# A change to a kernel

A Trainium2 kernel in raw Bass. Each change is traced through the code before it is run; then its result is given, and at the end why.

## The inputs

The reference program's inputs, by name, type and shape:

~~~text
x: float32 [3125, 48]
src: int32 [103125]
dst: int32 [103125]
edge_attr_40: float32 [103125, 40]
edge_weight: float32 [103125]
node_type_119: int32 [3125]
node_vec: float32 [3125]
L1_gnn_W1: float32 [48, 40]
L1_gnn_b1: float32 [48]
L1_gnn_W2: float32 [48, 48]
L1_gnn_b2: float32 [48]
L1_gnn_emb: float32 [119, 32]
L1_gnn_adaptW: float32 [32, 32]
L1_gnn_gamma: float32 [48]
L1_gnn_beta: float32 [48]
~~~

## The kernel

This version passes the check below. Parts that the changes do not touch are left out, as marked.

~~~python
import numpy as np
import concourse.bass as bass
import concourse.mybir as mybir
from contextlib import ExitStack
F32 = mybir.dt.float32
F16 = mybir.dt.float16
BF16 = mybir.dt.bfloat16
F8 = mybir.dt.float8e4
I32 = mybir.dt.int32
ALU = mybir.AluOpType
ACT = mybir.ActivationFunctionType
AX = mybir.AxisListType
NODES, EDGES, FEAT, RBF, TYPES, EMB = 3125, 103125, 48, 40, 119, 32
L = 125
NB = NODES // L
LANES = 128
BATCH = 5
RING = 3
TURNS = 54
CHUNKS = BATCH * RING * TURNS
SLACK = CHUNKS * LANES - EDGES
BE = BATCH * LANES
# ... lines 23 to 30 stand in the diff
DUMP = CHUNKS - EDGES // LANES
GROUP = 4
GROUPS = BLOCK // GROUP
ALL = NB * GROUPS
PAIRS = BLOCK // 2
PAIR_G = GROUP // 2
CAP = OWN * LANES
LAG = 6
# ... lines 39 to 49 stand in the diff
KEYW = 2 + REC
TW = FEAT + 1 + EMB
GW = TW + EMB
AW = FEAT + 1
MAGIC = 12582912.0
LN_EPS = 1e-5
TINY = 1e-8
def batch_of(it, k):
    return 3 * (it - LAG) + k
def groups_of(it, k):
    n = 2 * batch_of(it, k)
    return n, (1 if isinstance(n, int) and n == ALL - 1 else 2)
# ... lines 62 to 67 stand in the diff
    if not (isinstance(count, int) and count <= 0):
        engine.wait_ge(semaphore, count)
def build(nc, src_col, dst_col, src_row, dst_row, weight, attr_t, x, node_type, mult,
          w1t, b1, w2t, b2, emb, emb_t, adapt_t, gamma, beta, out):
    ctx = ExitStack()
    with ctx:
        def sb(name, shape, dt=F32):
            return ctx.enter_context(nc.sbuf_tensor(name, shape, dt))
        def sem(name):
            return ctx.enter_context(nc.semaphore(name))
        def dram(name, shape, dt=F32):
            return nc.dram_tensor(name, shape, dt, kind="Internal").ap()
        records = dram("records", ((OVER_AT + OVER) * LANES, REC))
        bucket_dram = dram("bucket_dram", (CHUNKS * LANES,), F16)
        sblk_dram = dram("sblk_dram", (CHUNKS * LANES,), F16)
        ends_dram = dram("ends_dram", (NB * NB,))
        over_dram = dram("over_dram", (OCOLS * L, 4), I32)
        adj_dram = dram("adj_dram", (LANES, ALL * PAIR_G * LANES), BF16)
        hot_dram = dram("hot_dram", (LANES, ALL * GROUP * LANES), BF16)
        turned_dram = dram("turned_dram", (LANES, ALL * GROUP * LANES), BF16)
        emb_dram = dram("emb_dram", (TYPES, 2 * EMB))
        iota_l = sb("iota_l", [128, LANES], BF16)
        iota_g = sb("iota_g", [128, LANES, GROUP], BF16)
        iota_nb = sb("iota_nb", [128, NB], BF16)
        lane = sb("lane", [128, 1])
        earlier = sb("earlier", [LANES, LANES], BF16)
        ident = sb("ident", [128, 128], BF16)
# ... lines 95 to 97 left out
        none = sb("none", [LANES, LANES], BF16)
        ones_l = sb("ones_l", [LANES, NB])
        chunk_no = sb("chunk_no", [LANES, CHUNKS], F16)
# ... lines 101 to 108 left out
        keys_or_work = sb("keys_or_work", [LANES, 2 * NB * TW])
        ends_b = keys_or_work[0:L, 0:NB * NB]
        past = keys_or_work[0:L, NB * NB:2 * NB * NB]
        key_i = keys_or_work[:, 0:2 * CHUNKS].bitcast(I32).rearrange("p (k t) -> p k t", k=2)
        krow_i = keys_or_work[:, 2 * CHUNKS:4 * CHUNKS].bitcast(I32).rearrange("p (k t) -> p k t", k=2)
# ... lines 114 to 130 left out
        meta = meta_or_parts[:, :].rearrange("p (t i) -> p t i", i=3)
# ... lines 132 to 134 left out
        room = room_or_got[:, :].rearrange("p (t i) -> p t i", i=4)
# ... lines 136 to 139 left out
        def got_room(words):
            at = got_at[0]
# ... lines 142 to 148 left out
        row16 = sb("row16", [LANES, 2, CHUNKS], F16)
        late_p = sb("late_p", [LANES, 1])
        late_no = sb("late_no", [NB, 1])
        count_sb = sb("count_sb", [NB, 4, NB])
        over_sb = sb("over_sb", [NB, NB])
# ... lines 154 to 159 left out
        blank = sb("blank", [128, BLOCK // 2, REC])
# ... lines 161 to 177 left out
        group_of = sb("group_of", [L, BATCH])
        fold = sb("fold", [L, NB])
        counted = sb("counted", [L, BATCH, NB])
        folded = sb("folded", [L, NB])
        pos_r = sb("pos_r", [LANES, 2 * RING, BATCH], I32)
# ... lines 183 to 187 left out
        n1 = sb("n1", [L, 4, NB])
        dinv = sb("dinv", [L, NB])
# ... lines 190 to 198 stand in the diff
            used[0] += words
            assert used[0] <= arena_words
            view = arena[0:rows, at:at + words]
# ... lines 202 to 207 left out
        o_rec = carve(LANES, REC)
# ... lines 209 to 220 left out
        def bank(b, rows, cols, at=0):
# ... lines 222 to 228 left out
        pair_ps = bank(3, L, L)
        total_ps = bank(5, NB, NB)
        rowpre_ps = bank(6, NB, 1)
        many_ps = bank(6, 1, 1, 8)
        late_ps = bank(6, NB, 1, 16)
# ... lines 234 to 241 stand in the diff
            rest_made prod_made added over_summed acc_step step late_made late_done
            ostep dstep root_arg root_done parts_made hot_made adj_done adj_copied turn_done turn_copied col_done many_made ends_in
            ends_stored otab_made otab_stored over_blank over_in over_hot over_counts over_adj over_used
            over_turn over_turned over_got over_got_copied over_ad over_msg over_split over_part msg_made
# ... lines 246 to 251 stand in the diff
        hot_stored = [sem(f"hot_stored{k}") for k in range(RING)]
        adj_stored = [sem(f"adj_stored{k}") for k in range(RING)]
        turned_stored = [sem(f"turned_stored{k}") for k in range(RING)]
        col_in = [sem(f"col_in{k}") for k in range(COLS)]
        recs_in = [sem(f"recs_in{u}") for u in range(BUFS)]
        block = ctx.enter_context(nc.Block())
        HEAD = LAG + 2
        def turns(engine, body):
            for it in range(HEAD):
                for k in range(RING):
                    body(it, k, it % 2, it // 2)
            with engine.Fori(0, (TURNS - HEAD) // 2) as i:
                for half in range(2):
                    for k in range(RING):
# ... lines 266 to 271 stand in the diff
        def shadowed(it, k, back):
            jt, jk = batches_before(it, k, back)
            return (jt, jk) if not isinstance(jt, int) or jt >= LAG else None
        TAIL = [(it, k) for it in range(TURNS, LAG + TURNS_G) for k in range(RING) if 2 * batch_of(it, k) < ALL]
# ... lines 276 to 279 left out
        def overflowing(engine):
            engine.wait_ge(S["many_made"], 2)
            return engine.If(engine.value_load(many_i[0:1, 0:1], min_val=0, max_val=OVER) > 0)
# ... lines 283 to 302 left out
        def _(sp):
            sp.dma_start(key_i[:, 0, :], src_col).then_inc(S["keys_in"], 16)
            sp.dma_start(key_i[:, 1, :], dst_col).then_inc(S["keys_in"], 16)
            sp.dma_start(krow_i[:, 0, :], src_row).then_inc(S["rows_in"], 16)
            sp.dma_start(krow_i[:, 1, :], dst_row).then_inc(S["rows_in"], 16)
            sp.dma_start(embt_sb[:, :], emb_t).then_inc(S["small_in"], 16)
            sp.dma_start(adapt_sb[:, :], adapt_t).then_inc(S["small_in"], 16)
            sp.dma_start(embtab[:, 0:EMB], emb).then_inc(S["small_in"], 16)
            sp.wait_ge(S["pads_made"], 4)
            for i in range(2):
                sp.dma_start(w1t_sb[i * SET2:i * SET2 + RBF, i * SET2:i * SET2 + FEAT], w1t).then_inc(S["small_in"], 16)
                sp.dma_start(b1_sb[i * SET2:i * SET2 + FEAT, :], b1).then_inc(S["small_in"], 16)
                sp.dma_start(w2b_sb[i * SET2:i * SET2 + FEAT, i * FEAT:(i + 1) * FEAT], w2t).then_inc(S["small_in"], 16)
                sp.dma_start(w2b_sb[SET2 + FEAT:SET2 + FEAT + 1, i * FEAT:(i + 1) * FEAT], b2).then_inc(S["small_in"], 16)
            sp.dma_start(w_sb[:, :], weight).then_inc(S["weight_in"], 16)
            sp.dma_start(x_sb[:, :, :], x.rearrange("(b p) f -> p b f", p=L)).then_inc(S["nodes_in"], 16)
            sp.dma_start(type_sb[:, :], node_type).then_inc(S["nodes_in"], 16)
            sp.dma_start(mult_sb[:, :], mult).then_inc(S["nodes_in"], 16)
            sp.dma_start(gamma_sb[:, :], gamma.to_broadcast([L, FEAT])).then_inc(S["gemb_in"], 16)
# ... lines 322 to 328 stand in the diff
            bucket_row = bucket_dram.rearrange("(a e) -> a e", a=1)
            sblk_row = sblk_dram.rearrange("(a e) -> a e", a=1)
            by_pair = records[0:SLOTS * LANES, :].rearrange("(q l s) c -> l q (s c)", l=LANES, s=2)
            def load_batch(k, e0):
                sp.dma_start(attr_r[0:RBF, k, :], attr_t[:, bass.ds(e0, WIDE)]).then_inc(batch_in[k], 16)
                sp.dma_start(attr_r[SET2:SET2 + RBF, k, 0:BE - WIDE], attr_t[:, bass.ds(e0 + WIDE, BE - WIDE)]).then_inc(batch_in[k], 16)
                sp.dma_start(brow_r[:, k, :], bucket_row[:, bass.ds(e0, BE)].to_broadcast([LANES, BE])).then_inc(batch_in[k], 16)
                sp.dma_start(srow_r[:, k, :], sblk_row[:, bass.ds(e0, BE)].to_broadcast([NB, BE])).then_inc(batch_in[k], 16)
            def hold(semaphore, count):
                wait(sp, semaphore, count)
                if not isinstance(count, int):
                    sp.nop(nofuse=True)
            def load_keys(it, odd, times):
                pairs = TURN_G * PAIR_G
                if isinstance(it, int):
                    pairs = min(pairs, ALL * PAIR_G - (it - LAG) * pairs)
# ... lines 345 to 348 left out
                sp.dma_start(kspan[:, odd, 0:pairs, :], by_pair[:, bass.ds((it - LAG) * TURN_G * PAIR_G, pairs), FEAT + 1:2 * REC]).then_inc(kspan_in[odd], 16)
# ... lines 350 to 374 left out
            def load_col(j, slot, use):
                last = (GROUPS * (j + 1) - 1) // 2
# ... lines 377 to 399 left out
            def load_over(layer):
                def load(o, n):
                    sp.wait_ge(S["over_used"], n + 1)
                    sp.nop(nofuse=True)
                    sp.dma_start(o_rec, records[bass.ds((o + OVER_AT) * LANES, LANES), :]).then_inc(S["over_in"], 16)
                    sp.dma_start(o_offs[0:1, :], over_dram[bass.ds(o, 1), :]).then_inc(S["over_in"], 16)
                if layer == 0:
                    sp.sem_inc(S["over_used"], 1)
                over_slots(sp, layer, load)
                with overflowing(sp):
                    sp.wait_ge(S["over_used"], 1 + (layer + 1) * OVER)
                    sp.wait_ge(S["over_in"], 32 * (layer + 1) * OVER)
# ... lines 412 to 418 left out
            def load_group(n):
                u = n % BUFS
                wait(sp, S["part_used"], n - BUFS + 1)
                sp.dma_start(rec_s[:, u, :, :].rearrange("p (q s) c -> p q (s c)", s=2),
                             by_pair[:, n * PAIR_G:(n + 1) * PAIR_G, :]).then_inc(recs_in[u], 16)
# ... lines 424 to 433 left out
        def _(pool):
            made = S["const_made"]
            nc.gpsimd.iota(iota_g[:, :, :], [[1, LANES], [0, GROUP]], base=0, channel_multiplier=0,
                           allow_small_or_imprecise_dtypes=True).then_inc(made, 1)
            for tile, pattern, mul in ((iota_l, [[1, LANES]], 0), (iota_nb, [[1, NB]], 0), (lane, [[0, 1]], 1)):
                nc.gpsimd.iota(tile[:, :], pattern, base=0, channel_multiplier=mul,
# ... lines 440 to 446 stand in the diff
                                              (before_nb, ALU.is_gt, 0.0, 1, -1), (diag_cap, ALU.not_equal, float(CAP), -1, 1)):
                nc.gpsimd.affine_select(out=tile[:, :], in_=tile[:, :], compare_op=op, fill=fill, base=0,
# ... lines 449 to 455 stand in the diff
                    rows = min(BLOCK // 2, OVER - q * (BLOCK // 2))
                    at = (OVER_AT + q * (BLOCK // 2)) * LANES
                    pool.dma_start(records[at:at + rows * LANES, :].rearrange("(p r) c -> p r c", p=LANES),
                                   blank[:, 0:rows, :]).then_inc(S["over_blank"], 16)
                pool.dma_start(ends_dram.rearrange("(s d) -> s d", d=NB), ends_sb[:, :]).then_inc(S["ends_stored"], 16)
                pool.wait_ge(S["ends_stored"], 16)
                pool.dma_start(ends_b, ends_dram.rearrange("(a e) -> a e", a=1).to_broadcast([L, NB * NB])).then_inc(S["ends_in"], 16)
                pool.wait_ge(S["otab_made"], 1)
                pool.dma_start(over_dram.rearrange("(c p) k -> p c k", p=L), otab_i[:, :, :]).then_inc(S["otab_stored"], 16)
                pool.wait_ge(S["otab_stored"], 16)
# ... lines 466 to 471 stand in the diff
                pool.nop(nofuse=True)
                for c in range(BATCH):
                    pool.indirect_dma_start(records, bass.IndirectOffsetOnAxis(ap=pos_r[:, r, c:c + 1], axis=0),
                                            rec_r[:, r, c, :], None).then_inc(stored[r], 16)
            turns(pool, store_batch)
            pool.wait_ge(S["nodes_in"], 48)
            pool.wait_ge(S["embtab_stored"], 16)
            for b in range(NB):
                pool.indirect_dma_start(nemb[:, b, :], None, emb_dram,
                                        bass.IndirectOffsetOnAxis(ap=type_sb[:, b:b + 1], axis=0)).then_inc(S["emb_gathered"], 16)
            def multiply(n):
                u = n % 4
                pool.wait_ge(S["got_copied"], n + 1)
                wait(pool, S["added"], n - 3)
                nc.gpsimd.tensor_tensor(prod[:, u, :, :], got[:, u, :, 0:EMB], got[:, u, :, EMB:2 * EMB], ALU.mult).then_inc(S["prod_made"], 1)
            def split_last(n):
                u = n % 4
                pool.wait_ge(S["mid_made"], n + 1)
                nc.gpsimd.tensor_tensor(part[:, u, :, 2, :], rest[:, n % 2, :, :], part[:, u, :, 1, :], ALU.subtract).then_inc(S["part_made"], 1)
# ... lines 491 to 496 left out
            def split_over(o, n):
# ... lines 498 to 502 left out
                nc.gpsimd.tensor_tensor(rest[:, 0, 0, :], o_msg, hi, ALU.subtract).then_inc(done, 1)
# ... lines 504 to 507 left out
                nc.gpsimd.tensor_tensor(lo, rest[:, 0, 0, :], mid, ALU.subtract).then_inc(S["over_part"], 1)
                pool.wait_ge(S["over_part"], o + 1)
            over_slots(pool, 2, split_over)
        @block.scalar
# ... lines 512 to 520 stand in the diff
            act.wait_ge(S["small_in"], 16 * 11)
            act.wait_ge(S["meta_made"], 3)
            def shadow(it, k):
                n, of = groups_of(it, k)
                act.wait_ge(S["adj_done"], n + of)
                wait(act, adj_stored[k], 16 * (it - LAG))
                nc.scalar.activation(adj_s[:, k, 0:of * PAIR_G, :], counts_ps[:, 0:of * PAIR_G, :], ACT.Copy).then_inc(S["adj_copied"], 1)
                wait(act, turned_stored[k], 16 * (it - LAG))
# ... lines 529 to 531 left out
                    nc.scalar.activation(turned_s[:, k, p, :], turned_ps(p), ACT.Copy, saturate=False).then_inc(S["turn_copied"], 1)
            def sort_step(it, k, odd, times):
# ... lines 534 to 539 stand in the diff
                nc.scalar.activation(hid_r[0:SET2 + FEAT, k, :], hid_ps, ACT.Silu, bias=b1_sb[:, :]).then_inc(S["silu_done"], 1)
                of = shadowed(it, k, 1)
                if of:
                    shadow(*of)
            def put_gates(it, k, odd, times):
                m, r = it * RING + k, odd * RING + k
                act.wait_ge(S["gate_done"], m + 1)
                wait(act, stored[r], 16 * BATCH * times)
# ... lines 548 to 598 left out
        def _(pe):
            pe.wait_ge(S["small_in"], 16 * 11)
            nc.tensor.matmul(embw_ps, embt_sb[:, :], adapt_sb[:, :], start=True, stop=True).then_inc(S["embw_done"], 1)
            pe.wait_ge(S["const_made"], 17)
            for ps in (pair_ps, seen_ps.rearrange("p c b -> p (c b)"), deg_ps):
# ... lines 604 to 619 stand in the diff
            nc.tensor.matmul(total_ps, fold[:, :], folded[:, :], start=True, stop=True).then_inc(S["total_done"], 1)
            pe.wait_ge(S["rowtot_made"], 1)
            nc.tensor.matmul(rowpre_ps, before_nb[:, :], count_sb[:, 3, NB - 1:NB], start=True, stop=True).then_inc(S["rowpre_done"], 1)
            nc.tensor.matmul(many_ps, count_sb[:, 3, NB - 1:NB], ones_nb[:, 0:1], start=True, stop=True).then_inc(S["rowpre_done"], 1)
            pe.wait_ge(S["over_halved"], 1)
            pe.wait_ge(S["many_made"], 2)
            def sort_step(it, k):
                m = it * RING + k
                chunk = m * BATCH
                def count(c, lo, hi):
                    return nc.tensor.matmul(seen_ps[:, lo:hi, :], blk(src_hot, chunk + c),
                                            dst_hot[:, bass.ds(chunk + c, 1), :].to_broadcast([LANES, hi - lo, NB]),
                                            start=False, stop=False, skip_group_check=True)
                for c in range(BATCH - 1):
                    last = count(c, c + 1, BATCH)
                last.then_inc(S["seen_done"], 1)
# ... lines 636 to 638 left out
                wait(pe, S["silu_done"], m)
# ... lines 640 to 647 left out
                for c in range(BATCH):
                    for part_of in range(2):
                        last = nc.tensor.matmul(found_ps[:, c, :, :], srct_r[:, k, c * LANES:(c + 1) * LANES], seen_r[:, k, c, part_of, :, :],
# ... lines 651 to 656 left out
            def gates(m, k):
                pe.wait_ge(S["silu_done"], m + 1)
                wait(pe, S["gate_put"], BATCH * m)
                for j in range(HALF):
                    last = nc.tensor.matmul(gate_ps[:, j, :, :], hid_r[:, k, j * LANES:(j + 1) * LANES], w2b_sb[:, :],
                                            start=True, stop=True, skip_group_check=True)
                last.then_inc(S["gate_done"], 1)
            def degrees(m, k):
                pe.wait_ge(S["slane_made"], m + 1)
                for c in range(BATCH):
                    last = nc.tensor.matmul(deg_ps, slane_r[:, k, c, :], blk(src_hot, m * BATCH + c),
                                            start=False, stop=False, skip_group_check=True)
                last.then_inc(S["deg_done"], 1)
            def shadow(it, k):
# ... lines 671 to 673 left out
                for p in range(of):
                    for t in range(GROUP):
                        last = nc.tensor.matmul(counts_ps[:, PAIR_G * p + t // 2, :], hot[:, 2 * k + p, 1, :, t], hot[:, 2 * k + p, 0, :, t],
# ... lines 677 to 679 left out
                for p in range(of):
                    turned = turned_ps(p).rearrange("p (a s l) -> p a s l", a=2, s=GROUP)
                    for a in range(2):
                        for t in range(GROUP):
                            last = nc.tensor.transpose(turned[:, a, t, :], hot[:, 2 * k + p, a, :, t], ident[:, :])
# ... lines 685 to 703 left out
            def column(layer, i):
# ... lines 705 to 709 left out
                for q in range(PAIRS):
# ... lines 711 to 714 left out
                    last = nc.tensor.matmul(sums[:, FEAT:2 * FEAT], col_r[0:L, slot, q, :], y3[:, j * 3 * FEAT + 2 * FEAT:(j + 1) * 3 * FEAT],
# ... lines 716 to 729 left out
            for layer in range(2):
# ... lines 731 to 735 left out
                def over_step(o, n):
                    pe.wait_ge(S["over_hot"], n + 1)
                    nc.tensor.matmul(bank(5, LANES, LANES), o_hot[:, 1, :], o_hot[:, 0, :], start=True, stop=True,
                                     skip_group_check=True).then_inc(S["over_counts"], 1)
# ... lines 740 to 746 left out
            def gather(n):
# ... lines 748 to 750 left out
                for t in range(GROUP):
# ... lines 752 to 755 left out
                    for p in range(3):
                        last = nc.tensor.matmul(got_ps(n)[:, t, TW:GW], hot_t[0:L, u, 0, t, :], s3[:, p, b * EMB:(b + 1) * EMB],
                                                start=(p == 0), stop=(p == 2), skip_group_check=True)
                last.then_inc(S["got_done"], 1)
            def scatter(n):
                u, v = n % BUFS, n % 4
                pe.wait_ge(S["part_made"], n + 1)
                for t in range(GROUP):
# ... lines 764 to 766 left out
                    last = nc.tensor.matmul(sums[:, AW:2 * AW], hot_s[:, u, :, t], part[:, v, t, 2, :],
# ... lines 768 to 774 left out
            def over_step(o, n):
                pe.wait_ge(S["over_hot"], n + 1)
                turned = bank(5, LANES, LANES).bitcast(BF16).rearrange("p (a l) -> p a l", a=2)
                for a in range(2):
                    last = nc.tensor.transpose(turned[:, a, :], o_hot[:, a, :], ident[:, :])
# ... lines 780 to 785 left out
                for j in range(3):
                    last = nc.tensor.matmul(bank(6, LANES, EMB, TW), o_hot_t[0:L, 0, :], s3[:, j, bass.ds(s_at, EMB)],
# ... lines 788 to 790 left out
                nc.tensor.matmul(over_sums(AW), o_hot[:, 0, :], o_part[:, :, :],
                                 start=True, stop=True, skip_group_check=True).then_inc(S["over_summed"], 1)
            over_slots(pe, 2, over_step)
        @block.vector
        def _(dve):
            steps = [0]
            def link(ins):
                steps[0] += 1
                ins.then_inc(S["step"], 1)
                dve.wait_ge(S["step"], steps[0])
            osteps = [0]
            def olink(ins):
                osteps[0] += 1
                ins.then_inc(S["ostep"], 1)
                dve.wait_ge(S["ostep"], osteps[0])
            V = nc.vector
            for tile in (w1t_sb[:, :], b1_sb[:, :], w2b_sb[:, :], attr_r[:, :, :]):
                V.memset(tile, 0.0).then_inc(S["pads_made"], 1)
# ... lines 809 to 858 stand in the diff
            link(V.tensor_tensor(f[2], f[0], f[1], ALU.subtract))
            link(V.tensor_scalar(f[3], f[2], -1.0, 0.5, ALU.mult, ALU.min))
            link(V.scalar_tensor_tensor(f[1], f[2], 0.5, f[3], ALU.min, ALU.max))
            V.tensor_scalar(f[0], f[1], -2.0 * float(np.pi), float(np.pi) / 2, ALU.mult, ALU.add).then_inc(S["cut_arg"], 1)
            dve.wait_ge(S["cut_done"], 1)
            link(V.tensor_scalar(f[2], f[1], 0.5, 0.5, ALU.mult, ALU.add))
# ... lines 865 to 872 stand in the diff
            edges_n, room_n, slots_n, run_n = [count_sb[:, i, :] for i in range(4)]
            link(V.tensor_copy(edges_n, total_ps))
            dve.wait_ge(S["late_done"], 1)
            link(V.tensor_scalar(late_no[:, :], late_ps, 0.5, None, ALU.is_lt))
            link(V.tensor_scalar(room_n, diag_cap[:, :], float(CAP), late_no[:, 0:1], ALU.add, ALU.mult))
            link(V.tensor_tensor(slots_n, edges_n, room_n, ALU.subtract))
            link(V.tensor_scalar(slots_n, slots_n, (LANES - 1) / 2.0, 1.0 / LANES, ALU.add, ALU.mult))
            link(V.tensor_scalar(slots_n, slots_n, MAGIC, MAGIC, ALU.add, ALU.subtract))
            link(V.tensor_scalar(slots_n, slots_n, 0.0, None, ALU.max))
            V.tensor_tensor_scan(run_n, ones_nb[:, :], slots_n, 0.0, ALU.mult, ALU.add).then_inc(S["rowtot_made"], 1)
            dve.wait_ge(S["rowpre_done"], 2)
            dve.wait_ge(S["rowtot_made"], 1)
            link(V.tensor_tensor(over_sb[:, :], run_n, slots_n, ALU.subtract))
            link(V.tensor_scalar(over_sb[:, :], over_sb[:, :], rowpre_ps, float(OVER_AT), ALU.add, ALU.add))
            link(V.tensor_scalar(over_sb[:, :], over_sb[:, :], float(LANES), None, ALU.mult))
            V.tensor_tensor(over_sb[:, :], over_sb[:, :], room_n, ALU.subtract).then_inc(S["over_made"], 1)
            dve.wait_ge(S["over_made"], 1)
            over_at = [seen_r[:, :, :, i, 1, :].rearrange("p k c b -> p (k c) b") for i in range(2)]
            over_all = over_sb[:, :].rearrange("p (a b) -> p a b", a=1).to_broadcast([NB, RING * BATCH, NB])
            link(V.tensor_copy(over_at[0], over_all))
            V.tensor_tensor(over_at[1], over_all, over_at[0], ALU.subtract).then_inc(S["over_halved"], 1)
            V.tensor_scalar(ends_sb[:, :], run_n, rowpre_ps, None, ALU.add).then_inc(S["many_made"], 1)
            V.tensor_copy(many_i[:, :], many_ps).then_inc(S["many_made"], 1)
            with overflowing(dve):
                dve.wait_ge(S["ends_in"], 16)
                numb, srcb, dstb, work = [otab[:, i, :] for i in range(4)]
# ... lines 899 to 904 left out
                for i, (which, width) in enumerate(((dstb, 3 * FEAT), (dstb, TW), (srcb, EMB), (srcb, AW))):
                    last = V.tensor_scalar(otab_i[:, :, i], which, float(width), None, ALU.mult)
                last.then_inc(S["otab_made"], 1)
            def sort_step(it, k, odd, times, front=True, back=True):
# ... lines 909 to 913 left out
                _, rank, over, beyond, first, extra, at = [calc[:, i, :] for i in range(7)]
# ... lines 915 to 918 left out
                def lanes_and_rank(c):
                    if front:
                        ins = V.tensor_scalar(slane_r[:, k, c, :], iota_l[:, :], rec_r[:, r, c, FEAT + 1:FEAT + 2], None, ALU.is_equal)
# ... lines 922 to 928 left out
                    V.tensor_copy(room_r[:, k, :, :], room[:, bass.ds(chunk, BATCH), :]).then_inc(S["room_put"], 1)
# ... lines 930 to 948 left out
                    V.tensor_tensor(seen_r[:, k, :, 1, 0, :], seen_ps, seen_r[:, k, :, 0, 0, :], ALU.subtract).then_inc(S["seen_low"], 1)
# ... lines 950 to 1135 left out
            dve.wait_ge(S["gemb_in"], 32)
            for op, row in ((ALU.mult, gamma_sb), (ALU.add, beta_sb)):
                link(V.tensor_tensor(t_a[:, :, :], t_a[:, :, :], row[:, :].rearrange("p (a f) -> p a f", a=1).to_broadcast([L, NB, FEAT]), op))
# ... lines 1139 to 1142 left out
def kernel(x, src, dst, edge_attr_40, edge_weight, node_type_119, node_vec, L1_gnn_W1, L1_gnn_b1, L1_gnn_W2,
           L1_gnn_b2, L1_gnn_emb, L1_gnn_adaptW, L1_gnn_gamma, L1_gnn_beta):
    import concourse.bacc as _bacc
    from concourse.bass_utils import run_bass_kernel_spmd as _run
# ... lines 1147 to 1153 stand in the diff
        ("src_col", by_chunk(src)),
        ("dst_col", by_chunk(dst)),
        ("src_row", src.reshape(LANES, CHUNKS)),
        ("dst_row", dst.reshape(LANES, CHUNKS)),
        ("weight", by_chunk(more(np.asarray(edge_weight), np.zeros(SLACK)))),
        ("attr_t", attr.T),
        ("x", x),
        ("node_type", np.asarray(node_type_119).reshape(NB, L).T),
        ("mult", np.asarray(node_vec).reshape(NB, L).T),
        ("w1t", np.asarray(L1_gnn_W1).T),
# ... lines 1164 to 1174 left out
    for name, a in rows:
        a = np.ascontiguousarray(a)
        arrays[name] = a
        args.append(nc.dram_tensor(name, a.shape, mybir.dt.from_np(a.dtype), kind="ExternalInput").ap())
    for i, (shape, dtype) in enumerate(_OUTS):
        args.append(nc.dram_tensor(f"out_{i}", shape, mybir.dt.from_np(np.dtype(dtype)), kind="ExternalOutput").ap())
# ... lines 1181 to 1183 left out
~~~

## The check

Each version is built for the chip and then run in the instruction-level simulator with its race detector on. The run must end, and the outputs must be finite and agree with the reference within bounds. A version can fail by a data race, a semaphore race, a deadlock, NaN or inf, wrong values, a read of memory that it has not written, or a refusal by the build. The simulator fills memory that was never written with NaN and refuses most reads of bytes that still belong to an earlier tile.

## Change 1, to the kernel above

~~~diff
--- before.py
+++ after.py
@@ -23,8 +23,7 @@
 HALF = -(-BATCH // 2)
 SET2 = 64
 WIDE = HALF * LANES
-PIECES = 3
-STEP = 6
+STRIDE = CHUNKS // BATCH
 OWN = 2
 BLOCK = OWN * NB + 2
 SLOTS = NB * BLOCK
@@ -39,11 +38,15 @@
 TURN_G = 6
 LATE = BATCH * RING * (LAG - 2) - 12.5
 LATE_STEP = 32.5
+EARLY = 97.5
+SHIFT = int(EARLY - LATE) // 2
+REACH = (EARLY + LATE) / 2
+BLANKS_FIRST = 6
 TURNS_G = -(-ALL // TURN_G)
 COLS = 11
 BUFS = 7
 GOTS = 3
-OVER_AT = SLOTS + DUMP * BLOCK
+OVER_AT = SLOTS + OWN * (NB + DUMP)
 OVER = CHUNKS + NB * NB
 OCOLS = -(-OVER // L)
 REC = FEAT + 3
@@ -62,6 +65,8 @@
 def batches_before(it, k, back):
     at = k - back
     return it + at // RING, at % RING
+def columns_by(m):
+    return min(NB, int((BATCH * m + BATCH - 1 + EARLY) // LATE_STEP) + 1)
 def uses_to(last, k):
     return (last - k) // RING + 1 if last >= k else 0
 def wait(engine, semaphore, count):
@@ -190,9 +195,11 @@
         arena_words = CHUNKS * NB
         arena = sb("arena", [128, arena_words])
         half = CHUNKS * NB
+        blk16 = sb("blk16", [LANES, 2, CHUNKS], BF16)
         both = arena[:, :].bitcast(BF16)
-        src_hot = both[:, 0:half].rearrange("p (t b) -> p t b", b=NB)
-        dst_hot = both[:, half:2 * half].rearrange("p (t b) -> p t b", b=NB)
+        src_by = both[:, 0:half].rearrange("p (b t) -> p b t", b=NB)
+        dst_by = both[:, half:2 * half].rearrange("p (b t) -> p b t", b=NB)
+        src_hot, dst_hot = [which.rearrange("p b t -> p t b") for which in (src_by, dst_by)]
         used = [0]
         def carve(rows, words, dt=F32):
             at = used[0]
@@ -234,8 +241,8 @@
         embw_ps = bank(7, TYPES, EMB)
         def sums_ps(b, width):
             return bank(b, LANES, 3 * width).rearrange("p (j f) -> p j f", j=3)
-        names = """keys_in rows_in weight_in small_in gemb_in nodes_in const_made blank_made blank_stored pads_made
-            rows_made rows_stored pairs_done folded_made ranked room_put seen_low over_halved embw_done
+        names = """keys_in rows_in weight_in small_in gemb_in nodes_in const_made blank_made pads_made
+            rows_made row_step rows_stored pairs_done folded_made ranked room_put seen_low over_halved embw_done
             embtab_made embtab_stored emb_gathered blocks_made total_done rowtot_made rowpre_done over_made
             cut_arg cut_done meta_made ones_made hid_done silu_done gate_done gate_put seen_done seen_put
             found_done found_read srct_made slane_made deg_done pos_made meta_put kcur_made hi_made mid_made
@@ -246,6 +253,7 @@
             gated_made adcw_made tot_made got_done got_copied part_made part_used out_made out_stored
             """.split()
         S = {name: sem(name) for name in names}
+        blanked = [sem(f"blanked{u}") for u in range(BLANKS_FIRST)]
         batch_in = [sem(f"batch_in{k}") for k in range(RING)]
         stored = [sem(f"stored{r}") for r in range(2 * RING)]
         kspan_in = [sem(f"kspan_in{u}") for u in range(2)]
@@ -266,6 +274,7 @@
                         body(i * 2 + HEAD + half, k, half, i + HEAD // 2)
         def batch_before(it, k, odd, times):
             return (it, k - 1, odd, times) if k else (it - 1, RING - 1, 1 - odd, times - (1 - odd))
+        assert BLANKS_FIRST + HEAD * RING - 1 >= NB and all(columns_by(m) <= BLANKS_FIRST + m for m in range(HEAD * RING))
         def all_stored(engine):
             for r in range(2 * RING):
                 engine.wait_ge(stored[r], 16 * BATCH * TURNS // 2)
@@ -322,7 +331,7 @@
             sp.dma_start(beta_sb[:, :], beta.to_broadcast([L, FEAT])).then_inc(S["gemb_in"], 16)
             sp.wait_ge(S["embtab_made"], 1)
             sp.dma_start(emb_dram, embtab[:, :]).then_inc(S["embtab_stored"], 16)
-            sp.wait_ge(S["rows_made"], 2)
+            sp.wait_ge(S["rows_made"], 1)
             sp.dma_start(bucket_dram.rearrange("(p t) -> p t", p=LANES), row16[:, 0, :]).then_inc(S["rows_stored"], 16)
             sp.dma_start(sblk_dram.rearrange("(p t) -> p t", p=LANES), row16[:, 1, :]).then_inc(S["rows_stored"], 16)
             sp.wait_ge(S["rows_stored"], 32)
@@ -440,7 +449,7 @@
                                allow_small_or_imprecise_dtypes=True).then_inc(made, 1)
             for tile, value in ((earlier, 1.0), (ident, 0.0), (before_nb, 1.0), (diag_cap, 0.0), (ones_nb, 1.0), (none, 0.0), (ones_l, 1.0)):
                 nc.gpsimd.memset(tile[:, :], value).then_inc(made, 1)
-            nc.gpsimd.iota(chunk_no[:, :], [[1, CHUNKS]], base=0, channel_multiplier=0,
+            nc.gpsimd.iota(chunk_no[:, :], [[1, CHUNKS]], base=SHIFT, channel_multiplier=0,
                            allow_small_or_imprecise_dtypes=True).then_inc(made, 1)
             pool.wait_ge(made, 12)
             for tile, op, fill, step, mul in ((earlier, ALU.is_gt, 0.0, -1, 1), (ident, ALU.not_equal, 1.0, -1, 1),
@@ -449,7 +458,20 @@
                                         pattern=[[step, tile.shape[1]]], channel_multiplier=mul).then_inc(made, 1)
             nc.gpsimd.iota(oslot[:, :], [[L, OCOLS]], base=0, channel_multiplier=1,
                            allow_small_or_imprecise_dtypes=True).then_inc(made, 1)
-            pool.wait_ge(S["blank_stored"], 16 * 2 * NB)
+            row_steps = []
+            row_f = [keys_or_work[:, (2 + i) * CHUNKS:(3 + i) * CHUNKS] for i in range(2)]
+            def row_step(ins):
+                ins.then_inc(S["row_step"], 1)
+                row_steps.append(ins)
+                pool.wait_ge(S["row_step"], len(row_steps))
+            pool.wait_ge(S["rows_in"], 32)
+            for i in range(2):
+                row_step(nc.gpsimd.tensor_copy(row_f[i], krow_i[:, i, :]))
+                row_step(nc.gpsimd.tensor_scalar(row_f[i], row_f[i], -float(L // 2), 1.0 / L, ALU.add, ALU.mult))
+                row_step(nc.gpsimd.tensor_scalar(row_f[i], row_f[i], MAGIC, MAGIC, ALU.add, ALU.subtract))
+            row_step(nc.gpsimd.tensor_copy(row16[:, 1, :], row_f[0]))
+            row_step(nc.gpsimd.tensor_scalar(row_f[0], row_f[0], float(NB), None, ALU.mult))
+            nc.gpsimd.tensor_tensor(row16[:, 0, :], row_f[0], row_f[1], ALU.add).then_inc(S["rows_made"], 1)
             with overflowing(pool):
                 pieces = -(-OVER * 2 // BLOCK)
                 for q in range(pieces):
@@ -466,6 +488,9 @@
                 pool.wait_ge(S["over_blank"], 16 * pieces)
             def store_batch(it, k, odd, times):
                 m, r = it * RING + k, odd * RING + k
+                if isinstance(it, int):
+                    for j in range(columns_by(m - 1) if m else 0, columns_by(m)):
+                        pool.wait_ge(blanked[j % BLANKS_FIRST], 32 * (j // BLANKS_FIRST + 1))
                 pool.wait_ge(S["gate_put"], BATCH * m + BATCH)
                 pool.wait_ge(S["pos_made"], m + 1)
                 pool.wait_ge(S["meta_put"], m + 1)
@@ -512,9 +537,13 @@
         def _(act):
             act.wait_ge(S["blank_made"], 2)
             rows = BLOCK // 2 * LANES
-            for b in range(2 * NB):
-                act.dma_start(records[b * rows:(b + 1) * rows, :].rearrange("(p r) c -> p r c", p=LANES),
-                              blank[:, :, :]).then_inc(S["blank_stored"], 16)
+            def put_blanks(j):
+                wait(act, blanked[j % BLANKS_FIRST], 32 * (j // BLANKS_FIRST))
+                for b in (2 * j, 2 * j + 1):
+                    act.dma_start(records[b * rows:(b + 1) * rows, :].rearrange("(p r) c -> p r c", p=LANES),
+                                  blank[:, :, :]).then_inc(blanked[j % BLANKS_FIRST], 16)
+            for j in range(BLANKS_FIRST):
+                put_blanks(j)
             act.wait_ge(S["cut_arg"], 1)
             nc.scalar.activation(edge_f[:, 1, :], edge_f[:, 0, :], ACT.Sin).then_inc(S["cut_done"], 1)
             act.wait_ge(S["ones_made"], 1)
@@ -534,6 +563,8 @@
                 m = it * RING + k
                 act.wait_ge(S["seen_done"], m + 1)
                 nc.scalar.activation(seen_r[:, k, :, 0, 0, :], seen_ps, ACT.Copy).then_inc(S["seen_put"], 1)
+                if isinstance(it, int) and BLANKS_FIRST + m < NB:
+                    put_blanks(BLANKS_FIRST + m)
                 if k or not isinstance(it, int) or it:
                     put_gates(*batch_before(it, k, odd, times))
                 act.wait_ge(S["hid_done"], m + 1)
@@ -604,16 +635,13 @@
                 nc.tensor.matmul(ps, none[:, 0:ps.shape[0]], none[:, 0:ps.shape[1]], start=True, stop=False, skip_group_check=True)
             def blk(which, t):
                 return which[:, bass.ds(t, 1), :].rearrange("p a b -> p (a b)")
-            for i in range(PIECES):
-                pe.wait_ge(S["blocks_made"], 2 * i + 2)
-                steps = CHUNKS // BATCH // STEP // PIECES
-                with pe.Fori(i * steps, (i + 1) * steps) as t:
-                    for j in range(STEP):
-                        chunks = bass.ds((t * STEP + j) * BATCH, BATCH)
-                        last = nc.tensor.matmul(pair_ps, src_hot[:, chunks, :].rearrange("p t b -> p (t b)"),
-                                                dst_hot[:, chunks, :].rearrange("p t b -> p (t b)"),
-                                                start=False, stop=False, skip_group_check=True)
-                    last.then_inc(S["pairs_done"], 1)
+            pe.wait_ge(S["blocks_made"], 2)
+            src_flat, dst_flat = [which.rearrange("p b t -> p (b t)") for which in (src_by, dst_by)]
+            for g in range(STRIDE):
+                every = slice(g, CHUNKS * NB, STRIDE)
+                last = nc.tensor.matmul(pair_ps, src_flat[:, every], dst_flat[:, every],
+                                        start=False, stop=False, skip_group_check=True)
+            last.then_inc(S["pairs_done"], 1)
             pe.wait_ge(S["late_made"], 1)
             nc.tensor.matmul(late_ps, ones_l[:, :], late_p[:, :], start=True, stop=True).then_inc(S["late_done"], 1)
             pe.wait_ge(S["folded_made"], 1)
@@ -809,50 +837,42 @@
             V.memset(blank[:, :, 0:FEAT + 1], 0.0).then_inc(S["blank_made"], 1)
             V.memset(blank[:, :, FEAT + 1:REC], -1.0).then_inc(S["blank_made"], 1)
             V.memset(hid_r[:, :, :], 1.0).then_inc(S["ones_made"], 1)
-            def block_of(out_f, in_i, work):
-                link(V.tensor_copy(work, in_i))
-                link(V.tensor_scalar(out_f, work, -float(L // 2), 1.0 / L, ALU.add, ALU.mult))
-                link(V.tensor_scalar(out_f, out_f, MAGIC, MAGIC, ALU.add, ALU.subtract))
+            def block_of(out, in_i, key_f, work):
+                link(V.tensor_copy(key_f, in_i))
+                link(V.tensor_scalar(work, key_f, -float(L // 2), 1.0 / L, ALU.add, ALU.mult))
+                link(V.tensor_scalar(out, work, MAGIC, MAGIC, ALU.add, ALU.subtract))
             f = [edge_f[:, i, :] for i in range(4)]
             dve.wait_ge(S["keys_in"], 32)
             dve.wait_ge(S["const_made"], 17)
-            block_of(f[0], key_i[:, 0, :], f[2])
-            V.scalar_tensor_tensor(meta[:, :, 1], f[0], -float(L), f[2], ALU.mult, ALU.add).then_inc(S["meta_made"], 1)
-            dve.wait_ge(S["meta_made"], 1)
-            block_of(f[1], key_i[:, 1, :], f[3])
-            V.scalar_tensor_tensor(meta[:, :, 2], f[1], -float(L), f[3], ALU.mult, ALU.add).then_inc(S["meta_made"], 1)
+            for i in range(2):
+                block_of(blk16[:, i, :], key_i[:, i, :], f[2 + i], f[i])
+            for a, which in enumerate((src_by, dst_by)):
+                for b in range(NB):
+                    last = V.tensor_scalar(which[:, b, :], blk16[:, a, :], float(b), None, ALU.is_equal)
+                last.then_inc(S["blocks_made"], 1)
+            sblk, dblk = blk16[:, 0, :], blk16[:, 1, :]
+            link(V.scalar_tensor_tensor(f[0], dblk, -LATE_STEP, chunk_no[:, :], ALU.mult, ALU.add))
+            link(V.tensor_tensor(f[1], f[0], f[0], ALU.mult))
+            link(V.tensor_scalar(f[0], f[1], REACH * REACH, None, ALU.is_ge))
+            V.tensor_reduce(late_p[:, :], f[0], AX.X, ALU.max).then_inc(S["late_made"], 1)
+            eye = ident[0:L, 0:L].rearrange("p (b t) -> p b t", t=BATCH)
+            V.tensor_reduce(group_of[:, :], eye.rearrange("p b t -> p t b"), AX.X, ALU.add)
+            link(V.tensor_reduce(fold[:, :], eye, AX.X, ALU.add))
+            link(V.tensor_scalar(f[0], f[0], -1.0, 1.0, ALU.mult, ALU.add))
+            for i in range(2):
+                V.scalar_tensor_tensor(meta[:, :, 1 + i], blk16[:, i, :], -float(L), f[2 + i], ALU.mult, ALU.add).then_inc(S["meta_made"], 1)
             dve.wait_ge(S["meta_made"], 2)
+            link(V.tensor_tensor(f[3], sblk, dblk, ALU.is_equal))
+            link(V.tensor_scalar(f[1], f[3], float(CAP), float(CAP), ALU.mult, ALU.add))
+            link(V.tensor_tensor(room[:, :, 3], f[1], f[0], ALU.mult))
+            link(V.scalar_tensor_tensor(room[:, :, 0], sblk, float(NB), dblk, ALU.mult, ALU.add))
+            link(V.tensor_scalar(f[2], sblk, float(OWN * LANES), None, ALU.mult))
+            link(V.scalar_tensor_tensor(room[:, :, 1], dblk, float(BLOCK * LANES), f[2], ALU.mult, ALU.add))
+            link(V.tensor_scalar(f[2], f[2], -1.0, float(OWN * NB * LANES - CAP), ALU.mult, ALU.add))
+            link(V.tensor_tensor(room[:, :, 2], f[2], f[3], ALU.mult))
             dve.wait_ge(S["embw_done"], 1)
             dve.wait_ge(S["small_in"], 16 * 11)
             V.tensor_copy(embtab[:, EMB:2 * EMB], embw_ps).then_inc(S["embtab_made"], 1)
-            piece = CHUNKS // PIECES
-            steps_of = iota_nb[:, :].rearrange("p (a b) -> p a b", a=1).to_broadcast([LANES, piece, NB])
-            for i in range(PIECES):
-                for which, blk_f in ((src_hot, f[0]), (dst_hot, f[1])):
-                    V.tensor_tensor(which[:, i * piece:(i + 1) * piece, :],
-                                    blk_f[:, i * piece:(i + 1) * piece].rearrange("p (t a) -> p t a", a=1).to_broadcast([LANES, piece, NB]),
-                                    steps_of, ALU.is_equal).then_inc(S["blocks_made"], 1)
-            eye = ident[0:L, 0:L].rearrange("p (c b) -> p c b", b=NB)
-            V.tensor_reduce(group_of[:, :], eye, AX.X, ALU.add)
-            V.tensor_reduce(fold[:, :], eye.rearrange("p c b -> p b c"), AX.X, ALU.add)
-            link(V.scalar_tensor_tensor(room[:, :, 0], f[0], float(NB), f[1], ALU.mult, ALU.add))
-            link(V.tensor_scalar(f[2], f[0], float(OWN * LANES), None, ALU.mult))
-            link(V.scalar_tensor_tensor(room[:, :, 1], f[1], float(BLOCK * LANES), f[2], ALU.mult, ALU.add))
-            link(V.tensor_tensor(f[3], f[0], f[1], ALU.is_equal))
-            link(V.tensor_scalar(room[:, :, 3], f[3], float(CAP), float(CAP), ALU.mult, ALU.add))
-            link(V.tensor_scalar(f[2], f[2], -1.0, float(OWN * NB * LANES - CAP), ALU.mult, ALU.add))
-            link(V.tensor_tensor(room[:, :, 2], f[2], f[3], ALU.mult))
-            link(V.scalar_tensor_tensor(f[2], f[1], -LATE_STEP, chunk_no[:, :], ALU.mult, ALU.add))
-            link(V.tensor_scalar(f[2], f[2], LATE, None, ALU.is_ge))
-            V.tensor_reduce(late_p[:, :], f[2], AX.X, ALU.max).then_inc(S["late_made"], 1)
-            link(V.tensor_scalar(f[2], f[2], -1.0, 1.0, ALU.mult, ALU.add))
-            link(V.tensor_tensor(room[:, :, 3], room[:, :, 3], f[2], ALU.mult))
-            dve.wait_ge(S["rows_in"], 32)
-            block_of(f[0], krow_i[:, 0, :], f[2])
-            block_of(f[1], krow_i[:, 1, :], f[2])
-            V.tensor_copy(row16[:, 1, :], f[0]).then_inc(S["rows_made"], 1)
-            V.scalar_tensor_tensor(row16[:, 0, :], f[0], float(NB), f[1], ALU.mult, ALU.add).then_inc(S["rows_made"], 1)
-            dve.wait_ge(S["rows_made"], 2)
             dve.wait_ge(S["weight_in"], 16)
             link(V.tensor_scalar(f[0], w_sb[:, :], 1.0 / 12.0, None, ALU.mult))
             link(V.tensor_scalar(f[1], f[0], MAGIC, MAGIC, ALU.add, ALU.subtract))
@@ -865,8 +885,8 @@
             link(V.tensor_scalar(f[3], w_sb[:, :], 6.0, None, ALU.is_lt))
             V.tensor_tensor(meta[:, :, 0], f[2], f[3], ALU.mult).then_inc(S["meta_made"], 1)
             dve.wait_ge(S["meta_made"], 3)
-            dve.wait_ge(S["pairs_done"], CHUNKS // BATCH // STEP)
-            link(V.tensor_tensor(counted[:, :, :], pair_ps.rearrange("p (c b) -> p c b", b=NB),
+            dve.wait_ge(S["pairs_done"], 1)
+            link(V.tensor_tensor(counted[:, :, :], pair_ps.rearrange("p (b t) -> p t b", t=BATCH),
                                  group_of[:, :].rearrange("p (c a) -> p c a", a=1).to_broadcast([L, BATCH, NB]), ALU.mult))
             V.tensor_reduce(folded[:, :], counted[:, :, :].rearrange("p c b -> p b c"), AX.X, ALU.add).then_inc(S["folded_made"], 1)
             dve.wait_ge(S["total_done"], 1)
@@ -1147,7 +1167,7 @@
     src, dst, attr = np.asarray(src), np.asarray(dst), np.asarray(edge_attr_40)
     more = lambda a, tail: np.concatenate([a, tail.astype(a.dtype)])
     none, nowhere = [NODES] * SLACK, [NODES + (e // LANES - EDGES // LANES) * L for e in range(EDGES, EDGES + SLACK)]
-    src, dst = more(src, np.array(none)), more(dst, np.array(nowhere))
+    src, dst = more(src, np.array(nowhere)), more(dst, np.array(none))
     attr = more(attr, np.zeros((SLACK, RBF)))
     by_chunk = lambda a: a.reshape(CHUNKS, LANES).T
     rows = [
~~~

### Trace

1. The diff, hunk by hunk.
 - Constants: STRIDE = 162 replaces PIECES and STEP. EARLY = 97.5, SHIFT = 25, REACH = 72.5 and BLANKS_FIRST = 6 are new. OVER_AT goes from 1560 to 1300 + 2*30 = 1360.
 - `columns_by(m)` is new.
 - Beside the arena: adds `blk16` (3240 bytes per partition); in the arena the one-hots become block-major `src_by`/`dst_by`, with `src_hot`/`dst_hot` as transposed views.
 - Semaphores: `blank_stored` goes; `row_step` and `blanked[0..5]` come.
 - An assert is added; SP waits `rows_made` 1 instead of 2.
 - Pool: `chunk_no` base 25; the row16 arithmetic moves here; `store_batch` waits on `blanked`.
 - ACT: blanks are issued as columns, six first and the rest inside `sort_step`.
 - PE: 162 strided pair matmuls. DVE: block, late, room and fold code is reordered.
 - Host: padding swaps, so src takes blocks 25..29 and dst takes block 25.

2. Padding and OVER_AT. Pads fill chunk 805 lanes 85..127 (43 edges) and chunks 806..809 (128 each). Their slot base is 25*52 + 2*sblk, that is 1350 to 1358. Each group has at most 128 edges against CAP 256, so the end is 1360 = OVER_AT. `by_pair` covers only slots 0..1299, so dump rows are not read through it. Bucket ids sblk*25+25 run from 650 to 750, exact in F16 and above the real maximum of 624.

3. Late test. `scalar_tensor_tensor(f[0], dblk, -LATE_STEP, chunk_no...)` gives chunk + 25 - 32.5d. Its square is at least 72.5² when chunk - 32.5d >= 47.5 or <= -97.5. The values are multiples of 0.5 whose squares fit fp32. Pads with d = 25 give -7.5 to -3.5, so they are not late. An in-room edge of chunk c therefore has d < (c+97.5)/32.5, which is what `columns_by` bounds.

4. Does Pool's row arithmetic corrupt its inputs? `row_f[i]` is exactly the words of `krow_i[:, i, :]`, so the first `tensor_copy` converts in place, element onto itself. Each of eight steps waits on `row_step`, and `row16[:, 1, :]` is copied before `row_f[0]` is multiplied. The last instruction increments `rows_made`, meeting SP's new wait of 1. `ends_b` and `past` end at word 1250, below 1620. The operands are SBUF only, legal for GpSimd.

5. Could Pool's new wait on `rows_in` 32 deadlock? SP issues both row loads at its start, with no wait in front. Pool adds nothing to `const_made` afterwards: 12 + 4 + 1 = 17 is already reached. No cycle here.

6. Pair matmul. `slice(g, CHUNKS * NB, STRIDE)` has 20250/162 = 125 elements for g from 0 to 161. Since 810 = 5*162, column b*5+t means chunk g+162t. `eye` is split `(b t)` with t=5, so `group_of` selects p%5, `fold` selects p//5, and `counted` reads `p (b t) -> p t b`. They agree. PE waits `blocks_made` 2, one increment per finished one-hot; DVE waits `pairs_done` 1, matching the single increment after g = 161.

7. `blk(src_hot, t)` now merges a size-1 axis of step 1 with 25 elements of step 810. The result is one strided axis. Whether the builder's rearrange accepts the size-1 merge is not printed, so this stays a small risk. For space, 3240 bytes are added and the total cannot be formed.

8. DVE reorder. `block_of` links each step, so `f[2]` and `f[3]` hold the float keys when `meta` is made. `meta_made` 2 is awaited before `f[3]` is overwritten. `f[0]` is reduced for `late_made`, then inverted and multiplied into `room[:, :, 3]`. The removed waits on rows concern work Pool now owns; SP takes the `rows_made` wait.

9. Blanks at first trips. Columns 0..5 are issued at once, two DMAs each on `blanked[j]`, reaching 32. At m=0 ACT issues column 6 after `blanked[0]` >= 32. Can column 6's increments satisfy Pool's wait for column 0? They start only after 32 was observed, so no. Pool at m=0 waits `columns_by(0)` = int(101.5//32.5)+1 = 4 columns.

10. Blanks at the last unrolled trips. ACT issues column 24 at m=18, having seen `blanked[0]` at 128, so columns 0..18 have been observed. Columns 19..24 are issued at m=13..18.

11. Who waits for columns 19..24? Pool's wait sits under `if isinstance(it, int):`, and `turns` unrolls only HEAD = 8 turns, m = 0..23. `columns_by(23)` = int(216.5//32.5)+1 = 7, so Pool waits columns 0..6 only. In the Fori turns `it` is not an int and no wait is emitted. Columns 7..18 can be ordered through ACT, if its `put_gates` raises `gate_put` (those increments are left out). Columns 19..24 would need `blanked[1..5]` >= 128 and `blanked[0]` >= 160. ACT's `put_blanks` waits never reach those values, and every `blanked` wait is in the diff. The removed `pool.wait_ge(S["blank_stored"], 16 * 2 * NB)` covered all 50 DMAs.

12. Does something else order them? Stores into column 19 can begin once 5m+101.5 >= 617.5, m = 104, long after in time but with no semaphore edge. `all_stored` and the readers see only `stored`, which counts Pool's scatters. Later DMAs on ACT's queue do not help here: no engine waits for the full semaphore count of any blank DMA from column 19 on. So blank writes to records rows of columns 19..24 and the indirect scatters into those rows form an unordered write/write pair, and the SP loads of those columns an unordered write/read pair.

13. Ranking. The arithmetic and counts close. The missing completion wait for the last six blank columns is present on every schedule, although in time the blanks should land early and values would likely be right. A race detector following DRAM should report it, unless it treats the queue as ordered. The size-1 merge is a lesser risk. A data race is the forecast.

Verdict before the run: it fails with a data race (chance of passing: 36 in 100).

### Result

The version failed with a data race.

~~~text
RaceCondition: Single-core race (core 0)
WRITE(records) without proper synchronization with prior op WRITE(records) that updates blanked1 to 112, but this WRITE only waited on blanked1 >= 96. Both are SDMA packets (numbered per (queue, engine) ring, over the whole run, in the order their producers registered them): prior is packets on HWDGE queue of Activation (qActDynamicHW) engines 0,1,2,3,4,5,6,7,8,9,10,11,12,13,14,15 (#38 on engine 0); current is packet #612 on SWDGE queue 0 (qPoolDynamic) engine 0: different DMA queues, and nothing but a waited semaphore orders packets across queues. Remedy: wait the earlier DMA's semaphore befo [cut]
Prior Instruction I-5185 : ACT DMACopy wait:S[blanked1]>=96 out=[dt.float32@records_set+6449664:[[1326, 128], [1, 1326]]] in=[dt.float32@blank_set:[[1326, 128], [1, 1326]]] queue=qActDynamicHW mode=Copy oob_is_err=True cce_op=AluOpType.bypass single_packet=False ant_dge_precooked=True  update:S[blanked1]+=16
Current Instruction I-3153 :  PL DMACopy out=[dt.float32@records_set:[[51, 357760], [1, 51]]] in=[dt.float32@rec_r_set+612:[[1530, 128], [1, 51]], dt.int32@pos_r_set+12:[[30, 128], [1, 1]], R[Pool_last_index_3151]] queue=qPoolDynamic mode=Copy oob_is_err=True cce_op=AluOpType.bypass single_packet=False ant_dge_precooked=False  update:S[stored2]+=16
~~~

## Trying a fix

Steps 11 and 12. The prior write is column 19's first DMA, offset 38 * 3328 * 51 = 6449664, raising `blanked1` to 112; the scatter is slot r=2, c=2. A repair must make Pool wait for every column before the Fori; the last unrolled trip can. The message is cut.

~~~diff
--- before.py
+++ after.py
@@ -490,5 +490,5 @@
                 m, r = it * RING + k, odd * RING + k
                 if isinstance(it, int):
-                    for j in range(columns_by(m - 1) if m else 0, columns_by(m)):
+                    for j in range(columns_by(m - 1) if m else 0, NB if m == HEAD * RING - 1 else columns_by(m)):
                         pool.wait_ge(blanked[j % BLANKS_FIRST], 32 * (j // BLANKS_FIRST + 1))
                 pool.wait_ge(S["gate_put"], BATCH * m + BATCH)
~~~

At m = 23 Pool now waits for columns 7 to 24, ending at `blanked[0]` 160 and the other five 128, the full totals. ACT issues column 24 at m = 18, so no cycle appears. For a smaller count, later increments follow ACT's own wait for it, so no semaphore race is expected. No space is added. A fault later in the run, hidden by this stop, is the remaining risk, and a modest one. Chance of passing: 84 in 100.

The patched version passed the check.

The run confirms that the wait at m = 23 clears the report; the patched version was not run on a chip. It cures the fault. It gives up overlap of blanks still in flight with batches from m = 23 on. "must make Pool wait for every column before the Fori" is too strong: a wait in the loop ahead of m = 104 would also order column 19, since stores reach it only from there. The printed assert still does not test this coverage.

## Why change 1 failed

Across queues nothing but a waited semaphore orders a DMA's writes before another DMA's packets, as the message says, and a wait for its full completion count shows that its data has landed, as the Trainium skill's DMA page says. Before the change Pool's one wait for all 50 blanks supplied that; after it no engine waits for the counts that columns 19 to 24 complete. A chip lacks the order too: a blank landing late would erase a record, but column 19's is issued at m = 13, so actual harm is improbable and was not run.

The trace in hindsight. Step 11 decided it, and step 10's count holds. Step 11's ordering of columns 7..18 through `put_gates` rests on left-out increments; the reported 96 fits it, as ACT's wait before column 19. The first result settles step 13's doubt about the checker, which does not take ACT's and Pool's queues as ordered with each other, and step 7's, since the build accepted the size-1 merge. The write/read pair of step 12 was not reported; in the patched version the wait at m = 23 puts all blanks before the loop's stores.

To carry over. When one bulk wait is split into per-piece waits emitted only in unrolled turns, check that every piece the hardware loop can touch is complete before that touch, by a wait in an unrolled turn, by a wait in the loop, or by an order through another engine; a producer's slot-reuse waits never cover its last round of pieces.
